# A change to a kernel

A Trainium2 kernel in raw Bass. Each change is traced through the code before it is run; then its result is given, and at the end why.

## The kernel

This version passes the check below. Parts that the changes do not touch are left out, as marked.

~~~python
from contextlib import ExitStack
import concourse.bass as bass
from concourse import mybir
F32 = mybir.dt.float32
F32R = mybir.dt.float32r
I32 = mybir.dt.int32
ALU = mybir.AluOpType
ACT = mybir.ActivationFunctionType
AX = mybir.AxisListType
P = 128
D = 512
B = 8
S = 512
T = B * S
NT = T // P
H = 16
HD = 32
LAT = 128
E = 16
FI = 256
SI = 1024
NTILE = (2 * T - E) // P + E
NROW = NTILE * P
EPS = 1e-5
SCALE = 1.0 / (HD ** 0.5)
class Plan:
    ENGINES = ("tensor", "vector", "scalar", "gpsimd", "sync")
    def __init__(self, new_sem):
        self.new_sem = new_sem
        self.queue = {e: [] for e in self.ENGINES}
        self.sem = {e: new_sem("s_" + e) for e in self.ENGINES}
        self.count = {e: 0 for e in self.ENGINES}
        self.dma_sem = {}
        self.dma_count = {}
        self.at = {}
    def op(self, engine, fn, waits=(), done=None):
        self.queue[engine].append((fn, tuple(waits), done is not None and (self.sem[engine], 1)))
        if done is not None:
            self.count[engine] += 1
            self.at[done] = (self.sem[engine], self.count[engine])
    def dma(self, engine, sem, copies, waits=(), done=None):
        if sem not in self.dma_sem:
            self.dma_sem[sem] = self.new_sem("d_" + sem)
            self.dma_count[sem] = 0
        for n, fn in enumerate(copies):
            self.queue[engine].append((fn, tuple(waits) if n == 0 else (), (self.dma_sem[sem], 16)))
            self.dma_count[sem] += 16
        if done is not None:
            self.at[done] = (self.dma_sem[sem], self.dma_count[sem])
    def last(self, name):
        out = []
        for e in ("tensor", "vector", "scalar", "gpsimd"):
            if self.count[e]:
                self.at[f"{name} {e}"] = (self.sem[e], self.count[e])
                out.append(f"{name} {e}")
        for s, c in self.dma_count.items():
            self.at[f"{name} {s}"] = (self.dma_sem[s], c)
            out.append(f"{name} {s}")
        return out
    def run(self, engine, eng):
        reached = {}
        for fn, waits, inc in self.queue[engine]:
            for w in waits:
                if w is None:
                    continue
# ... lines 66 to 70 left out
            if inc:
                ins.then_inc(*inc)
class Ring:
    def __init__(self, n):
        self.n, self.k, self.held = n, 0, [None] * n
    def next(self, reader):
        i = self.k % self.n
        self.k += 1
        before, self.held[i] = self.held[i], reader
        return i, before
class Carve:
    def __init__(self, room):
        self.room, self.at = room, 0
    def __call__(self, shape, dtype=F32):
        size = 1
        for d in shape[1:]:
# ... lines 87 to 96 left out
def placer(nc, stack, tag):
    n = [0]
    def place(shape, dtype=F32):
        n[0] += 1
        return stack.enter_context(nc.sbuf_tensor(f"{tag}{n[0]}", shape, dtype))[:]
    return place
def variance(pl, tag, mv, w, waits):
    pl.op("vector", lambda e: e.tensor_scalar(w[:, 0, :], mv[:, :, 1], EPS, None, ALU.add), waits, f"{tag} ve")
def root(pl, tag, w):
    pl.op("scalar", lambda e: e.activation(w[:, 1, :], w[:, 0, :], ACT.Sqrt), [f"{tag} ve"], f"{tag} sq")
def inverse_root(pl, tag, w):
    ve, s0, r0, t, r = (w[:, i, :] for i in range(5))
    pl.op("vector", lambda e: e.reciprocal(r0, s0), [f"{tag} sq"], f"{tag} r0")
    pl.op("vector", lambda e: e.tensor_tensor(t, r0, r0, ALU.mult), [f"{tag} r0"], f"{tag} t1")
    pl.op("vector", lambda e: e.tensor_tensor(t, t, ve, ALU.mult), [f"{tag} t1"], f"{tag} t2")
    pl.op("vector", lambda e: e.tensor_scalar(t, t, -0.5, 1.5, ALU.mult, ALU.add), [f"{tag} t2"], f"{tag} t3")
    pl.op("vector", lambda e: e.tensor_tensor(r, r0, t, ALU.mult), [f"{tag} t3"], f"{tag} rstd")
def offset(pl, tag, mv, w):
    pl.op("vector", lambda e: e.scalar_tensor_tensor(out=w[:, 3, :], in0=mv[:, :, 0], scalar=-1.0, in1=w[:, 4, :],
                                                     op0=ALU.mult, op1=ALU.mult), [f"{tag} rstd"], f"{tag} off")
def nested(pl, waits, engines):
    for n in engines:
        pl.queue[n].append((lambda e: e.nop(), tuple(waits), False))
def loader(pl):
    def raw(a):
        return a.bitcast(F32) if a.dtype == F32R else a
    def load(eng, sem, pairs, done, waits=()):
        pl.dma(eng, sem, [lambda e, o=o, i=i: e.dma_start(raw(o), raw(i)) for o, i in pairs], waits, done)
    return load
def program(nc, ins, out):
    x_d = ins["L0_attn_x"].rearrange("b (t p) d -> b p t d", p=P)
    out_d = out.rearrange("b s d -> (b s) d")
    dram = lambda n, shape: nc.dram_tensor(n, shape, F32).ap()
    x1_d, h_d, sh_d = (dram(n, [T, D]) for n in ("x1_scratch", "h_scratch", "sh_scratch"))
    yp_d = dram("yp_scratch", [NROW, D])
    id_d = dram("id_scratch", [NTILE, P])
    hT_d = dram("hT_scratch", [B, P, 4, S])
    kq_d = dram("kq_scratch", [3, P, 4, S])
    with ExitStack() as ctx:
        pl = Plan(lambda name: ctx.enter_context(nc.semaphore(name)))
        sb = lambda n, s: ctx.enter_context(nc.sbuf_tensor(n, s, F32))
        ident = sb("ident", [P, P])
        lg = sb("lg", [P, NT, E])
        banks = [ctx.enter_context(nc.psum_tensor(f"bank{i}", [P, S], F32)) for i in range(8)]
        pl.dma("sync", "ident", [lambda e: e.dma_start(ident[:], ins["c_ident"])], done="ident")
        with ExitStack() as st:
            tail = attention(pl, ins, placer(nc, st, "a"), banks, ident, lg, x_d, x1_d, h_d, hT_d, kq_d)
        with ExitStack() as st:
            parts = feed_forward(pl, ins, placer(nc, st, "f"), banks, ident, lg, tail, out_d, h_d, hT_d, sh_d, id_d, yp_d)
        with ExitStack() as st:
            combine(pl, placer(nc, st, "c"), x1_d, yp_d, out_d, *parts)
        nested(pl, pl.last("end"), ["sync"])
        block = ctx.enter_context(nc.Block())
        @block.tensor
        def _(e):
            pl.run("tensor", e)
        @block.vector
        def _(e):
            pl.run("vector", e)
        @block.scalar
        def _(e):
            pl.run("scalar", e)
        @block.gpsimd
        def _(e):
            pl.run("gpsimd", e)
        @block.sync
        def _(e):
            pl.run("sync", e)
def attention(pl, ins, tile, banks, ident, lg, x_d, x1_d, h_d, hT_d, kq_d):
    NG = 4
    NU = B * NG
    NP = 8
    RS = 3
# ... lines 170 to 172 left out
    KR = tile([P, 2, 4, S], F32R)
    pt = tile([P, NP, S])
    QR = tile([P, 2, 2, S], F32R)
# ... lines 176 to 198 left out
    mv = tile([P, 4, 2])
    rw = tile([P, 5, 4])
# ... lines 201 to 207 left out
    mx = tile([P, 4, 4])
# ... lines 209 to 212 left out
    SC, MX, MS, CT = banks[0:2], banks[2:5], banks[5:7], banks[7]
    ms, mxr, scr, ptr = Ring(2), Ring(3), Ring(2), Ring(NP)
    load = loader(pl)
# ... lines 216 to 234 left out
    def front_load(b):
        if b < B:
            load("sync", "x", [(xt[:], x_d[b])], f"x {b}", [f"xT {b - 1}"])
# ... lines 238 to 247 left out
        def apply(half):
            if half == 0:
                inverse_root(pl, t, rw)
                offset(pl, t, mv, rw)
            for i in (2 * half, 2 * half + 1):
                pl.op("scalar", lambda e, i=i: e.activation(xt[:, i, :], xt[:, i, :], ACT.Identity, bias=rw[:, 3, i:i + 1],
                                                            scale=rw[:, 4, i:i + 1]), [f"{t} off"], f"xn {b} {i}")
# ... lines 255 to 257 left out
        m, free = ms.next(ev)
# ... lines 259 to 265 left out
        w, bias, dst = {"kv": (wdkv, bdkv, ckv), "q": (wdq, bdq, cq), "r": (wr, br, krq)}[what]
        n = 2 * HD if what == "r" else LAT
        ev = f"c{what} {b}"
        m, free = ms.next(ev)
# ... lines 270 to 280 left out
        used = [f"stack {NG * (b - 2) + 3}", f"KR {b - 2}"] if b >= 2 else []
# ... lines 282 to 288 left out
    def front_v(b, i):
        ev = f"v {b} {i}"
        m, free = ms.next(ev)
        mm = f"v {b} mm" if i == 3 else f"vm {b} {i}"
        pl.op("tensor", lambda e: e.matmul(MS[m][:], ckv[:, i * P:(i + 1) * P], wuv[:], start=True, stop=True),
              [free, f"ckv {b}", "w2"], mm)
        pl.op("scalar", lambda e: e.copy(v[:, b % 2, i, :], MS[m][:]),
              [mm] + ([f"pv {NG * (b - 2) + 3} 3"] if b >= 2 else []), ev)
    def stack(u):
        b, g, z = u // NG, u % NG, u % RS
        y = b % 2
        def half(n, what, w, c, bias):
            ev = f"{what}lo {u}"
            mm = f"U {u} mm" if what == "q" else f"Uk {u}"
# ... lines 303 to 321 left out
    def top(u, j, i):
        z = u % RS
        m, free = mxr.next(f"mx {u} {j} {i}")
        pl.op("tensor", lambda e: e.matmul(MX[m][:], Qc[:, z, j, i * P:(i + 1) * P], Kc[:, z, j, :], start=True, stop=True),
              [free, f"stack {u}"], f"mxm {u} {j} {i}")
        pl.op("vector", lambda e: e.tensor_reduce(mx[:, i, j:j + 1], MX[m][:], AX.X, ALU.max),
              [f"mxm {u} {j} {i}", u and f"mtp {u - 1}" or None], f"mx {u} {j} {i}")
    def top_rows(u):
        b = u // NG
        m, free = ms.next(f"m {u}")
        for i in range(4):
            pl.op("tensor", lambda e, i=i: e.transpose(MS[m][0:4, i * P:(i + 1) * P], mx[:, i, :], ident[:]),
                  [free, f"mx {u} 3 3"], f"mtp {u}" if i == 3 else None)
        pl.op("scalar", lambda e: e.mul(QR[64:68, b % 2, u % 2, :], MS[m][0:4, :], -1.0),
              [f"mtp {u}", u >= 2 and f"sc {u - 2} 3 3" or None], f"m {u}")
# ... lines 337 to 339 left out
        m, free = scr.next(f"ex {u} {i} {j}")
        last = f"sc {u} {i} {j}"
# ... lines 342 to 345 left out
        p, used = ptr.next((f"pv {u} {i}", f"ac {u} {max(i, 1)} {j}"))
# ... lines 347 to 362 left out
    def normalise(u):
        b, g = u // NG, u % NG
        def total():
            m, free = ms.next(f"rd {u}")
            for j in range(4):
                pl.op("tensor", lambda e, j=j: e.matmul(MS[m][HD * j:HD * j + HD, :], ones[:], acc[:, j, :], start=True, stop=True),
                      [free, f"ac {u} 3 {j}", "ones"], f"den {u}" if j == 3 else None)
            pl.op("scalar", lambda e: e.copy(rden, MS[m][:]), [f"den {u}", u and f"cx {u - 1}" or None], f"rd {u}")
        def part(n):
            cut = slice(n * P, (n + 1) * P)
            pl.op("vector", lambda e: e.reciprocal(rden[:, cut], rden[:, cut]), [f"rd {u}"], f"rden {u} {n}")
            if n == 3:
                pl.op("gpsimd", lambda e: e.tensor_tensor(ctxT[:, g, :], ctxT[:, g, :], rden, ALU.mult),
                      [f"ctxc {u}", f"rden {u} {n}"], f"cx {u}")
        return [total] + [lambda n=n: part(n) for n in range(4)]
    def keep(u):
        b, g = u // NG, u % NG
        pl.op("scalar", lambda e: e.copy(ctxT[:, g, :], CT[:]), [f"pv {u} 3", b and f"o {b - 1}" or None], f"ctxc {u}")
    def project(b, i):
        ev = f"y {b} {i}"
        m, free = ms.next(ev)
# ... lines 384 to 392 left out
    def again(b):
        old = [f"x1s {b - 1}", f"h {b - 1} 3"] if b else ["KR sel 1"]
        load("sync", "x2", [(xb[:], x_d[b])], f"x2 {b}", old)
# ... lines 396 to 425 left out
        m, free = ms.next(ev)
# ... lines 427 to 434 left out
        m, free = ms.next(f"lg {b}")
# ... lines 436 to 442 left out
    def after(b):
        return ([lambda i=i: project(b, i) for i in range(4)], norm(b, 0), norm(b, 1),
                [lambda k=k: turn(b, k) for k in range(4)] + [lambda: route(b)])
    def before(b):
        return ([lambda k=k: front_transpose(b, k) for k in range(4)],
                [lambda w=w: front_proj(b, w) for w in ("kv", "q", "r")], [lambda i=i: front_v(b, i) for i in range(4)])
    def mixed(a, b):
        out = []
        for i in range(max(len(a), len(b))):
            out += a[i:i + 1] + b[i:i + 1]
        return out
# ... lines 454 to 464 left out
    m, free = ms.next("bias")
# ... lines 466 to 475 left out
    for u in range(NU):
# ... lines 477 to 489 left out
        for step in range(16):
            i, j = divmod(step, 4)
            scores(u, i, j)
            while nt < len(tops) and nt < (step + 1) * 16 // 14:
                top(u + 1, *tops[nt])
                nt += 1
            if j == 3 and i:
                values(u, i - 1)
            if step == 1 and u:
                values(u - 1, 3)
                keep(u - 1)
            if step == 14 and tops:
                top_rows(u + 1)
            while nf < len(fill) and step and nf * 15 < len(fill) * step:
                fill[nf]()
                nf += 1
    values(NU - 1, 3)
    keep(NU - 1)
    again(B - 1)
    return normalise(NU - 1) + sum(after(B - 1), [])
def feed_forward(pl, ins, tile, banks, ident, lg, tail, out_d, h_d, hT_d, sh_d, id_d, yp_d):
    NH = 2
    FIRST = 4
    LATER = 6
    LAST = NTILE - 1
    su = tile([P, 4, SI])
    hT = tile([P, NH, 4, S])
    sd = tile([P, 8, D])
    aT = tile([P, 8, S])
    ar = tile([P, 2, S])
    so = tile([P, 2, D])
    wup = tile([P, E, 4, FI])
    wdn = tile([P, E, 2, D])
    te = tile([1, NTILE + 1], I32)
    sl1 = tile([P, NT], I32)
    sl2 = tile([P, NT], I32)
    g1 = tile([P, NT])
    g2 = tile([P, NT])
    tok = tile([P, NT])
    ids = tile([NTILE, P])
    idx = tile([P, NTILE], I32)
    UP, DN, TR, T2 = banks[0:2], banks[2:4], (banks[4], banks[7]), banks[5:7]
    upr, dnr, arr, sor, htr = Ring(2), Ring(2), Ring(2), Ring(2), Ring(NH)
    load = loader(pl)
    shv = sh_d.rearrange("(t p) d -> t p d", p=P)
    ypv = yp_d.rearrange("(t p) d -> t p d", p=P)
    last_scores, last_values = f"sc {4 * B - 1} 3 3", f"pv {4 * B - 1} 3"
    over = [f"lg {B - 1}", f"x1s {B - 1}", f"h2s {B - 1}", f"hTs {B - 1}"]
    slot = {}
    def fetch(b):
        if b < B:
            slot[b], used = htr.next(f"up {b} 7")
            load("sync", f"hT{slot[b]}", [(hT[:, slot[b], :, :], hT_d[b])], f"hT2 {b}",
                 [used or (f"pv {4 * B - 5} 3", last_values)[slot[b]], f"hTs {b}"])
    def shared(b, beside, take, rate=1):
        def step():
            for _ in range(rate):
                if beside:
                    beside.pop(0)()
        start = {0: [last_values, f"ac {4 * B - 1} 3 3", f"ex {4 * B - 1} 3 3", f"mx {4 * B - 1} 3 3"],
                 FIRST: [f"ed {LAST}", f"ear {LAST}", f"yo {LAST}"]}.get(b, [])
        for i in range(8):
            m, free = upr.next(f"ar {b} {i}")
            for k in range(4):
                pl.op("tensor", lambda e, m=m, i=i, k=k: e.matmul(UP[m][:], su[:, k, i * P:(i + 1) * P], hT[:, slot[b], k, :],
                                                                  start=k == 0, stop=k == 3),
                      [free, f"hT2 {b}", "su"] + start, f"up {b} {i}" if k == 3 else None)
            r, used = arr.next(f"aT {b} {i}")
            pl.op("scalar", lambda e, m=m, r=r: e.activation(ar[:, r, :], UP[m][:], ACT.Relu),
                  [f"up {b} {i}", used] + start, f"ar {b} {i}")
            pl.op("scalar", lambda e, r=r, i=i: e.activation(aT[:, i, :], ar[:, r, :], ACT.Square),
                  [f"ar {b} {i}", b and f"dn {b - 1} 3" or None], f"aT {b} {i}")
            step()
        fetch(b + NH)
        for i in range(4):
            m, free = dnr.next(f"so {b} {i}")
            for k in range(8):
                pl.op("tensor", lambda e, m=m, i=i, k=k: e.matmul(DN[m][:], aT[:, k, i * P:(i + 1) * P], sd[:, k, :],
                                                                  start=k == 0, stop=k == 7),
                      [free, f"aT {b} {k}", "sd"], f"dn {b} {i}" if k == 7 else None)
            take(b, i, DN[m])
            step()
    def store(b, i, bank):
        r, used = sor.next(f"sos {b} {i}")
        pl.op("scalar", lambda e: e.copy(so[:, r, :], bank[:]), [f"dn {b} {i}", used], f"so {b} {i}")
        load("sync", f"sos{r}", [(shv[4 * b + i], so[:, r, :])], f"sos {b} {i}", [f"so {b} {i}"])
    w_in = lambda n, e_: ins[n][e_].rearrange("(k p) n -> p k n", p=P)
    load("sync", "su", [(su[:], ins["L0_ffn_shared_up"].rearrange("(k p) n -> p k n", p=P))], "su",
         [f"r {B - 1}", f"xT {B - 1}"])
    fetch(0)
    load("sync", "sd", [(sd[:], ins["L0_ffn_shared_down"].rearrange("(k p) n -> p k n", p=P))], "sd", [last_scores])
    fetch(1)
    for f in tail[0:5]:
        f()
    early, late = choose(pl, ins, wdn[:, LATER:, :, :].rearrange("p e k n -> p (e k n)"), load, lg, TR, te, sl1, sl2, g1, g2,
                         over)
    def prepare():
        load("sync", "wdn", [(wdn[:, e_, :, :], w_in("L0_ffn_w_down", e_)) for e_ in range(LATER)], "wdn first", over)
        load("sync", "tok", [(tok, ins["c_tok"])], "tok", over)
        pl.op("gpsimd", lambda e: e.memset(ids, 0.0), over, "ids 0")
        load("sync", "ids0", [(id_d, ids)], "ids zero", ["ids 0"])
        early()
    beside = tail[5:] + [prepare]
    shared(0, beside, store, 2)
    load("sync", "wup", [(wup[:, e_, :, :], w_in("L0_ffn_w_up", e_)) for e_ in range(E)], "wup",
         [last_scores, f"stack {4 * B - 1}", f"cx {4 * B - 1}"])
    beside += [lambda: None] * (9 - len(beside)) + [late]
    shared(1, beside, store)
    load("sync", "wdn2", [(wdn[:, e_, :, :], w_in("L0_ffn_w_down", e_)) for e_ in range(LATER, E)], "wdn", ["sl2", "wdn first"])
    flat = id_d.rearrange("t (p o) -> (t p) o", o=1)
    for t in range(NT):
        pl.dma("gpsimd", "idp", [
            lambda e, t=t, sl=sl: e.indirect_dma_start(flat, bass.IndirectOffsetOnAxis(sl[:, t:t + 1], 0), tok[:, t:t + 1], None)
            for sl in (sl1, sl2)], ["tok", "sl1", "sl2", "ids zero"], f"idp {t}")
    for b in range(2, FIRST):
        shared(b, beside, store)
    for f in beside:
        f()
    load("sync", "ids1", [(ids, id_d)], "ids", [f"idp {NT - 1}"])
    pl.op("tensor", lambda e: e.transpose(T2[0][:, 0:NTILE], ids, ident[0:NTILE, 0:NTILE]), ["ids"] + over, "idT")
    pl.op("vector", lambda e: e.tensor_copy(idx, T2[0][:, 0:NTILE]), ["idT"], "idx")
    b = FIRST - 1
    experts(pl, ident, load, h_d, idx, ypv, wup, wdn, te, TR, T2, UP, DN, aT, ar, so, sor,
            ["idx", f"ar {b} 7", f"aT {b} 7", f"dn {b} 3", f"so {b} 3"])
    return load, shared, FIRST, shv, sl1, sl2, g1, g2
def choose(pl, ins, room, load, lg, TR, te, sl1, sl2, g1, g2, over):
    n = [0]
    prev = list(over)
    def vec(fn, waits=(), done=None):
        name = done or f"choose {n[0]}"
        n[0] += 1
        pl.op("vector", fn, prev + list(waits), name)
        prev[:] = [name]
    room = Carve(room)
    tile = lambda name, shape, rows=P: room([rows] + shape)
    sc, s, msk, eq, oh1, oh2, A, cum, cu2, tmp = (tile(f"b{i}", [NT, E]) for i in range(10))
    tot = tile("tot", [NT, E])
    gs = tile("gs", [NT, 4])
    gm = tile("gm", [NT, 4])
    p4 = [tile(f"p4{i}", [NT * 4, 2]) for i in range(2)]
    q4 = [tile(f"q4{i}", [NT * 4]) for i in range(3)]
    mx = tile("mx", [NT])
    den = tile("den", [NT])
    nte = tile("nte", [2, E])
    cst = tile("cst", [E])
    low = tile("low", [4, 4])
    upp = tile("upp", [4, 4])
    k128 = tile("k128", [NT])
    tid = tile("tid", [NTILE + 1])
    big = tile("big", [E * NT])
    tbig = tile("tbig", [NTILE + 1, E], 1)
    eb = tile("eb", [E])
    tri = tile("tri", [P])
    onesf = tile("onesf", [P])
    tef = tile("tef", [NTILE + 1], 1)
    ntv = tile("ntv", [E])
    shp = [P, NT, E]
    flat = lambda a: a[:].rearrange("p t e -> p (t e)")
    def early():
        pl.op("gpsimd", lambda e: e.memset(onesf[:], 1.0), over, "onesf")
        load("sync", "cc", [(eb[:], ins["L0_ffn_e_bias"].partition_broadcast(P)), (tri[:], ins["c_tri"]),
                            (cst[:], ins["c_desc"].partition_broadcast(P)),
                            (low[:], ins["c_low"].rearrange("a b -> (a b)").partition_broadcast(P).rearrange("p (a b) -> p a b", b=4)),
                            (upp[:], ins["c_upp"].rearrange("a b -> (a b)").partition_broadcast(P).rearrange("p (a b) -> p a b", b=4)),
                            (k128[:], ins["c_k128"].partition_broadcast(P)),
                            (tid[:], ins["c_tid"].partition_broadcast(P))], "cc", over)
        pl.op("scalar", lambda e: e.activation(sc[:], lg[:], ACT.Sigmoid), prev, "sig")
        vec(lambda e: e.tensor_tensor(s[:], sc[:], eb[:].unsqueeze(1).broadcast_to(shp), ALU.add), ["sig", "cc"])
        pr = s[:].rearrange("p t (g h c) -> p (t g) h c", g=4, c=2)
        vec(lambda e: e.tensor_tensor(p4[0][:], pr[:, :, :, 0], pr[:, :, :, 1], ALU.max))
        vec(lambda e: e.tensor_tensor(p4[1][:], pr[:, :, :, 0], pr[:, :, :, 1], ALU.min))
        vec(lambda e: e.tensor_tensor(q4[0][:], p4[0][:, :, 0], p4[0][:, :, 1], ALU.max))
        vec(lambda e: e.tensor_tensor(q4[1][:], p4[0][:, :, 0], p4[0][:, :, 1], ALU.min))
        vec(lambda e: e.tensor_tensor(q4[2][:], p4[1][:, :, 0], p4[1][:, :, 1], ALU.max))
        vec(lambda e: e.tensor_tensor(q4[1][:], q4[1][:], q4[2][:], ALU.max))
        vec(lambda e: e.tensor_tensor(gs[:].rearrange("p t g -> p (t g)"), q4[0][:], q4[1][:], ALU.add))
        s44 = [P, NT, 4, 4]
        t4 = tmp[:].rearrange("p t (i j) -> p t i j", j=4)
        e4 = eq[:].rearrange("p t (i j) -> p t i j", j=4)
        gi = gs[:].unsqueeze(3).broadcast_to(s44)
        gj = gs[:].unsqueeze(2).broadcast_to(s44)
        vec(lambda e: e.tensor_tensor(t4, gj, gi, ALU.is_gt))
        vec(lambda e: e.tensor_tensor(e4, gj, gi, ALU.is_ge))
        vec(lambda e: e.tensor_tensor(t4, t4, upp[:].unsqueeze(1).broadcast_to(s44), ALU.mult))
        vec(lambda e: e.tensor_tensor(e4, e4, low[:].unsqueeze(1).broadcast_to(s44), ALU.mult))
        vec(lambda e: e.tensor_tensor(t4, t4, e4, ALU.add))
        vec(lambda e: e.tensor_reduce(gm[:], t4, AX.X, ALU.add))
        vec(lambda e: e.tensor_scalar(gm[:], gm[:], 1.5, None, ALU.is_lt))
        vec(lambda e: e.tensor_tensor(msk[:].rearrange("p t (g c) -> p t g c", c=4), s[:].rearrange("p t (g c) -> p t g c", c=4),
                                      gm[:].unsqueeze(3).broadcast_to(s44), ALU.mult))
        for oh, g in ((oh1, g1), (oh2, g2)):
            vec(lambda e: e.tensor_reduce(mx[:], msk[:], AX.X, ALU.max))
            vec(lambda e: e.tensor_tensor(eq[:], msk[:], mx[:].unsqueeze(2).broadcast_to(shp), ALU.is_equal))
            vec(lambda e: e.tensor_tensor(eq[:], eq[:], cst[:].unsqueeze(1).broadcast_to(shp), ALU.mult))
            vec(lambda e: e.tensor_reduce(mx[:], eq[:], AX.X, ALU.max))
            vec(lambda e, oh=oh: e.tensor_tensor(oh[:], eq[:], mx[:].unsqueeze(2).broadcast_to(shp), ALU.is_equal))
            vec(lambda e, oh=oh: e.tensor_tensor(tmp[:], oh[:], sc[:], ALU.mult))
            vec(lambda e, g=g: e.tensor_reduce(g[:], tmp[:], AX.X, ALU.add))
            if oh is oh1:
                vec(lambda e: e.scalar_tensor_tensor(out=msk[:], in0=oh1[:], scalar=-3.0e38, in1=msk[:], op0=ALU.mult, op1=ALU.add))
        vec(lambda e: e.tensor_tensor(den[:], g1[:], g2[:], ALU.add))
        vec(lambda e: e.tensor_scalar(den[:], den[:], 1e-20, None, ALU.add))
        vec(lambda e: e.reciprocal(den[:], den[:]))
        vec(lambda e: e.tensor_tensor(g1[:], g1[:], den[:], ALU.mult))
        vec(lambda e: e.tensor_tensor(g2[:], g2[:], den[:], ALU.mult), done="weights")
        vec(lambda e: e.tensor_tensor(A[:], oh1[:], oh2[:], ALU.add), done="A")
    def late():
        m0, m1 = 0, 1
        pl.op("tensor", lambda e: e.matmul(TR[m0][:], tri[:], flat(A), start=True, stop=True), ["A", "cc", f"ctxc {4 * B - 1}", f"mx {4 * B - 1} 3 3"], "prefix mm")
        pl.op("tensor", lambda e: e.matmul(TR[m1][:], onesf[:], flat(A), start=True, stop=True), ["A", "onesf"], "total mm")
        vec(lambda e: e.tensor_copy(flat(tot), TR[m1][:]), ["total mm"], "total")
        a, c = cum, cu2
        vec(lambda e: e.tensor_copy(flat(cum), flat(tot)))
        for sh in (1, 2, 4, 8, 16):
# ... lines 704 to 707 left out
        vec(lambda e: e.tensor_tensor(bv, a[:, NT - 1, :].unsqueeze(2).broadcast_to([P, E, NT]),
                                      k128[:].unsqueeze(1).broadcast_to([P, E, NT]), ALU.is_gt))
        x, y = 0, 1
        vec(lambda e: e.tensor_reduce(ntv[:], bv, AX.X, ALU.add))
        vec(lambda e: e.tensor_copy(nte[:, 0, :], ntv[:]))
        for sh in (1, 2, 4, 8):
            vec(lambda e, x=x, y=y, sh=sh: e.tensor_tensor(nte[:, y, sh:], nte[:, x, sh:], nte[:, x, :E - sh], ALU.add))
            vec(lambda e, x=x, y=y, sh=sh: e.tensor_copy(nte[:, y, :sh], nte[:, x, :sh]))
            x, y = y, x
        s1 = [1, NTILE + 1, E]
        vec(lambda e: e.tensor_tensor(tbig[:], nte[0:1, x, :].unsqueeze(1).broadcast_to(s1),
                                      tid[0:1, :].unsqueeze(2).broadcast_to(s1), ALU.is_le))
        vec(lambda e: e.tensor_reduce(tef[:], tbig[:], AX.X, ALU.add))
        vec(lambda e: e.tensor_scalar(tef[:], tef[:], float(E - 1), float(4 * FI), ALU.min, ALU.mult))
        vec(lambda e: e.tensor_copy(te[:], tef[:]), done="te")
        vec(lambda e: e.tensor_tensor(nte[:, y, :], nte[:, x, :], ntv[:], ALU.subtract))
        vec(lambda e: e.tensor_scalar(nte[:, y, :], nte[:, y, :], float(P), None, ALU.mult))
        vec(lambda e: e.tensor_tensor(flat(a), flat(a), flat(tot), ALU.subtract))
        vec(lambda e: e.tensor_tensor(a[:], a[:], nte[:, y, :].unsqueeze(1).broadcast_to(shp), ALU.add))
        vec(lambda e: e.tensor_tensor(flat(a), flat(a), TR[m0][:], ALU.add), ["prefix mm"], "prefix")
        for oh, sl, nm in ((oh1, sl1, "sl1"), (oh2, sl2, "sl2")):
            vec(lambda e, oh=oh: e.tensor_tensor(tmp[:], oh[:], a[:], ALU.mult))
            vec(lambda e: e.tensor_reduce(mx[:], tmp[:], AX.X, ALU.add))
            vec(lambda e, sl=sl: e.tensor_copy(sl[:], mx[:]), done=nm)
    return early, late
def experts(pl, ident, load, h_d, idx, ypv, wup, wdn, te, TR, T2, UP, DN, room, ar, yo, yor, before):
    ht, htr = room[:, 0:3, :], Ring(3)
    hTt = room[:, 3:5, :]
    aT = room[:, 5, :].rearrange("p (z f) -> p z f", z=2)
    av = ar[:, :, FI:]
    ar = ar[:, :, 0:FI]
    hbuf = {}
    def fetch(i):
        k, used = htr.next(f"eT {i}")
        hbuf[i] = k
        pl.dma("gpsimd", f"ht{k}", [
            lambda e: e.indirect_dma_start(ht[:, k, :], None, h_d, bass.IndirectOffsetOnAxis(idx[:, i:i + 1], 0))],
            [used] + (before if i < 3 else []), f"ht {i}")
    for i in range(3):
        fetch(i)
    wu = wup[:].rearrange("p e k n -> p (e k n)")
    wd = wdn[:].rearrange("p e k n -> p (e k n)")
    reg = {}
    def turn(i):
        z = i % 2
        for k in range(4):
            pl.op("tensor", lambda e, k=k: e.transpose(TR[z][:, k * P:(k + 1) * P], ht[:, hbuf[i], k * P:(k + 1) * P], ident[:]),
                  [f"ht {i}", f"hTt {i - 2}" if i >= 2 else "prefix"], f"eT {i}" if k == 3 else None)
        pl.op("scalar", lambda e: e.copy(hTt[:, z, :], TR[z][:]), [f"eT {i}", f"eu {i - 2}" if i >= 2 else None], f"hTt {i}")
        if i + 3 < NTILE:
            fetch(i + 3)
    def up(i):
        z = i % 2
        def go(e, k):
            if k == 0:
                reg[i] = e.value_load(te[0:1, i:i + 1], min_val=0, max_val=(E - 1) * 4 * FI)
            return e.matmul(UP[z][:, 0:FI], hTt[:, z, k * P:(k + 1) * P], wu[:, bass.ds(reg[i] + k * FI, FI)],
                            start=k == 0, stop=k == 3)
# ... lines 766 to 772 left out
    def turn2(i):
        z = i % 2
        for k in range(2):
            pl.op("tensor", lambda e, k=k: e.transpose(T2[z][:, k * P:(k + 1) * P], av[:, z, k * P:(k + 1) * P], ident[:]),
                  [f"eav {i}", f"eaT {i - 2}" if i >= 2 else "idx"], f"eT2 {i}" if k == 1 else None)
        pl.op("vector", lambda e: e.tensor_copy(aT[:, z, :], T2[z][:, 0:FI]), [f"eT2 {i}", f"ed {i - 2}" if i >= 2 else None], f"eaT {i}")
    def down(i):
        z = i % 2
        for k in range(2):
            pl.op("tensor", lambda e, k=k: e.matmul(DN[z][:], aT[:, z, k * P:(k + 1) * P], wd[:, bass.ds(reg[i] + k * D, D)],
                                                    start=k == 0, stop=k == 1),
                  [f"eaT {i}", "wdn", f"yo {i - 2}" if i >= 2 else None], f"ed {i}" if k == 1 else None)
        r, used = yor.next(f"yps {i}")
        pl.op("scalar", lambda e: e.copy(yo[:, r, :], DN[z][:]), [f"ed {i}", used], f"yo {i}")
        load("sync", f"yps{r}", [(ypv[i], yo[:, r, :])], f"yps {i}", [f"yo {i}"])
    for i in range(NTILE + 3):
        if i < NTILE:
            turn(i)
        if 0 <= i - 1 < NTILE:
            up(i - 1)
        if 0 <= i - 2 < NTILE:
            turn2(i - 2)
        if 0 <= i - 3 < NTILE:
            down(i - 3)
def combine(pl, tile, x1_d, yp_d, out_d, load, shared, first, shv, sl1, sl2, g1, g2):
    R = 8
    over = [f"ed {NTILE - 1}", f"yps {NTILE - 2}", f"yps {NTILE - 1}"]
    tile([P, 9 * 4 * S])
    ya, yc, x1, sh = (tile([P, R, D]) for _ in range(4))
    stats = tile([P, R, 6])
    mv = tile([P, R, 1, 2])
    rw = tile([P, R, 5, 1])
    x1v = x1_d.rearrange("(t p) d -> t p d", p=P)
    outv = out_d.rearrange("(t p) d -> t p d", p=P)
    early = 4 * first
    order = []
    for b in range(first, B):
        order += list(range(4 * (b - first), 4 * (b - first) + 4)) + list(range(4 * b, 4 * b + 4))
    place = {t: n for n, t in enumerate(order)}
    def gather(n):
        if n >= NT:
            return
        t, z = order[n], n % R
        old = over + ([f"cs {order[n - R]}"] if n >= R else [])
        for w, sl in ((ya, sl1), (yc, sl2)):
            pl.dma("gpsimd", f"cg{z}", [lambda e, w=w, sl=sl: e.indirect_dma_start(
                w[:, z, :], None, yp_d, bass.IndirectOffsetOnAxis(sl[:, t:t + 1], 0))], old, f"cg {t}")
        load("sync", f"cx{z}", [(x1[:, z, :], x1v[t])], f"cxl {t}", old)
        if t < early:
            load("sync", f"csh{z}", [(sh[:, z, :], shv[t])], f"csh {t}", old)
    def add(t, base, ready):
        z = place[t] % R
        for w, g, src, before, name in ((ya, g1, base, [ready, f"cg {t}"], f"cf {t}"), (yc, g2, sh[:, z, :], [f"cf {t}"], f"cf2 {t}")):
            old = [f"cs {order[place[t] - R]}"] if place[t] >= R else over
            pl.op("vector", lambda e, w=w, g=g, src=src: e.scalar_tensor_tensor(
                out=sh[:, z, :], in0=w[:, z, :], scalar=g[:, t:t + 1], in1=src, op0=ALU.mult, op1=ALU.add), before + old, name)
        pl.op("vector", lambda e: e.bn_stats(stats[:, z, :], sh[:, z, :]), [f"cf2 {t}"], f"cst {t}")
        pl.op("vector", lambda e: e.bn_aggr(mv[:, z, 0, :], stats[:, z, :]), [f"cst {t}"], f"cmv {t}")
        variance(pl, f"c{t}", mv[:, z], rw[:, z], [f"cmv {t}"])
    def finish(t):
        z = place[t] % R
        root(pl, f"c{t}", rw[:, z])
        inverse_root(pl, f"c{t}", rw[:, z])
        pl.op("vector", lambda e: e.tensor_scalar(sh[:, z, :], sh[:, z, :], mv[:, z, 0, 0:1], rw[:, z, 4, 0:1],
                                                  ALU.subtract, ALU.mult), [f"c{t} rstd"], f"cn {t}")
        pl.op("vector", lambda e: e.tensor_tensor(x1[:, z, :], x1[:, z, :], sh[:, z, :], ALU.add),
              [f"cn {t}", f"cxl {t}"], f"co {t}")
        load("sync", f"cs{z}", [(outv[t], x1[:, z, :])], f"cs {t}", [f"co {t}"])
    for n in range(R):
        gather(n)
    late = []
    def settle():
        for t in late:
            finish(t)
            gather(place[t] + R)
        late.clear()
    def take(b, i, bank):
        t = 4 * b + i
        settle()
        add(t, bank[:], f"dn {b} {i}")
        pl.at[f"so {b} {i}"] = pl.at[f"cf {t}"]
        late.append(t)
    def early_tile(t):
        settle()
        add(t, sh[:, place[t] % R, :], f"csh {t}")
        late.append(t)
    for b in range(first, B):
        beside = [settle] + [lambda t=t: early_tile(t) for t in range(4 * (b - first), 4 * (b - first) + 4)]
        shared(b, [f for s in beside for f in (s, lambda: None)][0:-1], take)
    settle()
_INS = ["L0_attn_x", "L0_attn_W_DKV", "L0_attn_b_DKV", "L0_attn_W_DQ", "L0_attn_b_DQ", "L0_attn_W_UK", "L0_attn_b_UK",
        "L0_attn_W_UV", "L0_attn_b_UV", "L0_attn_W_UQ", "L0_attn_b_UQ", "L0_attn_W_KR", "L0_attn_b_KR", "L0_attn_W_QR",
        "L0_attn_b_QR", "L0_attn_W_O", "L0_attn_b_O", "L0_ffn_e_bias", "L0_ffn_w_up",
        "L0_ffn_w_down", "L0_ffn_shared_up", "L0_ffn_shared_down"]
def _constants():
    import math
    import numpy as np
    pos = np.arange(S, dtype=np.float32)[:, None]
    div = np.exp(np.arange(0, HD, 2, dtype=np.float32) * np.float32(-math.log(10000.0) / HD))
    pe = np.zeros((S, HD), np.float32)
    pe[:, 0::2] = np.sin(pos * div)
    pe[:, 1::2] = np.cos(pos * div)
    one = np.ones((4, 4), np.float32)
    return {
        "c_ident": np.eye(P, dtype=np.float32),
        "c_pe": np.ascontiguousarray(pe.T),
        "c_tri": np.triu(np.ones((P, P), np.float32), 1),
        "c_desc": np.arange(E, 0, -1).astype(np.float32),
        "c_low": np.tril(one, -1),
        "c_upp": np.triu(one, 1),
        "c_k128": (P * np.arange(NT)).astype(np.float32),
        "c_tok": np.arange(T, dtype=np.float32).reshape(NT, P).T.copy(),
        "c_sel": np.ascontiguousarray(np.broadcast_to(np.eye(4, dtype=np.float32)[:, :, None], (4, 4, S))),
        "c_tid": np.arange(NTILE + 1).astype(np.float32),
    }
def kernel(**inputs):
    import numpy as np
    import concourse.bacc as bacc
    from concourse.bass_utils import run_bass_kernel_spmd
    nc = bacc.Bacc("TRN2", target_bir_lowering=False, num_devices=1)
    given = {n: np.ascontiguousarray(inputs[n]) for n in _INS}
    given["c_rwT"] = np.ascontiguousarray(np.asarray(inputs["L0_ffn_router_weight"]).T)
    for n in ("L0_attn_b_UK", "L0_attn_b_UQ", "L0_attn_b_UV"):
        given[n] = np.ascontiguousarray(given[n].reshape(D // P, P).T)
    given.update(_constants())
    arrays, aps = {}, {}
    for n, a in given.items():
        arrays[f"in_{n}"] = a
        aps[n] = nc.dram_tensor(f"in_{n}", a.shape, mybir.dt.from_np(a.dtype), kind="ExternalInput").ap()
    out = nc.dram_tensor("out_0", (B, S, D), F32, kind="ExternalOutput").ap()
    program(nc, aps, out)
    r = run_bass_kernel_spmd(nc, [arrays], core_ids=[0])
    return r.results[0]["out_0"]
~~~

## The check

Each version is built for the chip and then run in the instruction-level simulator with its race detector on. The run must end, and the outputs must be finite and agree with the reference within bounds. A version can fail by a data race, a semaphore race, a deadlock, NaN or inf, wrong values, a read of memory that it has not written, or a refusal by the build. The simulator fills memory that was never written with NaN and refuses most reads of bytes that still belong to an earlier tile.

## Change 1, to the kernel above

~~~diff
--- before.py
+++ after.py
@@ -129,7 +129,6 @@
     dram = lambda n, shape: nc.dram_tensor(n, shape, F32).ap()
     x1_d, h_d, sh_d = (dram(n, [T, D]) for n in ("x1_scratch", "h_scratch", "sh_scratch"))
     yp_d = dram("yp_scratch", [NROW, D])
-    id_d = dram("id_scratch", [NTILE, P])
     hT_d = dram("hT_scratch", [B, P, 4, S])
     kq_d = dram("kq_scratch", [3, P, 4, S])
     with ExitStack() as ctx:
@@ -142,7 +141,7 @@
         with ExitStack() as st:
             tail = attention(pl, ins, placer(nc, st, "a"), banks, ident, lg, x_d, x1_d, h_d, hT_d, kq_d)
         with ExitStack() as st:
-            parts = feed_forward(pl, ins, placer(nc, st, "f"), banks, ident, lg, tail, out_d, h_d, hT_d, sh_d, id_d, yp_d)
+            parts = feed_forward(pl, ins, placer(nc, st, "f"), banks, ident, lg, tail, out_d, h_d, hT_d, sh_d, yp_d)
         with ExitStack() as st:
             combine(pl, placer(nc, st, "c"), x1_d, yp_d, out_d, *parts)
         nested(pl, pl.last("end"), ["sync"])
@@ -507,10 +506,11 @@
     keep(NU - 1)
     again(B - 1)
     return normalise(NU - 1) + sum(after(B - 1), [])
-def feed_forward(pl, ins, tile, banks, ident, lg, tail, out_d, h_d, hT_d, sh_d, id_d, yp_d):
+def feed_forward(pl, ins, tile, banks, ident, lg, tail, out_d, h_d, hT_d, sh_d, yp_d):
     NH = 2
-    FIRST = 4
+    FIRST = 3
     LATER = 6
+    ROOM = 13
     LAST = NTILE - 1
     su = tile([P, 4, SI])
     hT = tile([P, NH, 4, S])
@@ -526,7 +526,8 @@
     g1 = tile([P, NT])
     g2 = tile([P, NT])
     tok = tile([P, NT])
-    ids = tile([NTILE, P])
+    row = tile([P, P])
+    slots = [(tile([P, NT]), tile([P, NT])) for _ in range(2)]
     idx = tile([P, NTILE], I32)
     UP, DN, TR, T2 = banks[0:2], banks[2:4], (banks[4], banks[7]), banks[5:7]
     upr, dnr, arr, sor, htr = Ring(2), Ring(2), Ring(2), Ring(2), Ring(NH)
@@ -537,7 +538,7 @@
     over = [f"lg {B - 1}", f"x1s {B - 1}", f"h2s {B - 1}", f"hTs {B - 1}"]
     slot = {}
     def fetch(b):
-        if b < B:
+        if b < FIRST:
             slot[b], used = htr.next(f"up {b} 7")
             load("sync", f"hT{slot[b]}", [(hT[:, slot[b], :, :], hT_d[b])], f"hT2 {b}",
                  [used or (f"pv {4 * B - 5} 3", last_values)[slot[b]], f"hTs {b}"])
@@ -546,8 +547,7 @@
             for _ in range(rate):
                 if beside:
                     beside.pop(0)()
-        start = {0: [last_values, f"ac {4 * B - 1} 3 3", f"ex {4 * B - 1} 3 3", f"mx {4 * B - 1} 3 3"],
-                 FIRST: [f"ed {LAST}", f"ear {LAST}", f"yo {LAST}"]}.get(b, [])
+        start = [last_values, f"ac {4 * B - 1} 3 3", f"ex {4 * B - 1} 3 3", f"mx {4 * B - 1} 3 3"] if b == 0 else []
         for i in range(8):
             m, free = upr.next(f"ar {b} {i}")
             for k in range(4):
@@ -581,38 +581,53 @@
     fetch(1)
     for f in tail[0:5]:
         f()
-    early, late = choose(pl, ins, wdn[:, LATER:, :, :].rearrange("p e k n -> p (e k n)"), load, lg, TR, te, sl1, sl2, g1, g2,
+    early, late = choose(pl, ins, wdn[:, LATER:, :, :].rearrange("p e k n -> p (e k n)"), load, lg, TR, te, sl1, sl2, slots, g1, g2,
                          over)
     def prepare():
         load("sync", "wdn", [(wdn[:, e_, :, :], w_in("L0_ffn_w_down", e_)) for e_ in range(LATER)], "wdn first", over)
-        load("sync", "tok", [(tok, ins["c_tok"])], "tok", over)
-        pl.op("gpsimd", lambda e: e.memset(ids, 0.0), over, "ids 0")
-        load("sync", "ids0", [(id_d, ids)], "ids zero", ["ids 0"])
+        load("sync", "tok", [(tok, ins["c_tok"]), (row, ins["c_row"].partition_broadcast(P))], "tok", over)
         early()
     beside = tail[5:] + [prepare]
     shared(0, beside, store, 2)
     load("sync", "wup", [(wup[:, e_, :, :], w_in("L0_ffn_w_up", e_)) for e_ in range(E)], "wup",
          [last_scores, f"stack {4 * B - 1}", f"cx {4 * B - 1}"])
-    beside += [lambda: None] * (9 - len(beside)) + [late]
+    beside += [lambda: None] * (7 - len(beside)) + [late]
     shared(1, beside, store)
-    load("sync", "wdn2", [(wdn[:, e_, :, :], w_in("L0_ffn_w_down", e_)) for e_ in range(LATER, E)], "wdn", ["sl2", "wdn first"])
-    flat = id_d.rearrange("t (p o) -> (t p) o", o=1)
-    for t in range(NT):
-        pl.dma("gpsimd", "idp", [
-            lambda e, t=t, sl=sl: e.indirect_dma_start(flat, bass.IndirectOffsetOnAxis(sl[:, t:t + 1], 0), tok[:, t:t + 1], None)
-            for sl in (sl1, sl2)], ["tok", "sl1", "sl2", "ids zero"], f"idp {t}")
+    load("sync", "wdn2", [(wdn[:, e_, :, :], w_in("L0_ffn_w_down", e_)) for e_ in range(LATER, ROOM)], "wdn most", ["slots", "wdn first"])
+    space = wdn[:, ROOM:, :, :].rearrange("p e k n -> p (e k n)")
+    width = P + NTILE
+    deep = 14
+    made = []
+    def spread(n):
+        t, c = divmod(n, 2)
+        q, w = slots[c]
+        at = n % deep * width
+        lhs, rhs = space[:, at:at + P], space[:, at + P:at + width]
+        used = f"inv {n - deep}" if n >= deep else None
+        pl.op("vector", lambda e: e.tensor_scalar(lhs, row, w[:, t:t + 1], None, ALU.is_equal), ["slots", "tok", used], f"one {n}")
+        pl.op("vector", lambda e: e.tensor_scalar(rhs, row[:, 0:NTILE], q[:, t:t + 1], tok[:, t:t + 1], ALU.is_equal, ALU.mult),
+              ["slots", "tok", used], f"two {n}")
+        made.append(lambda: pl.op("tensor", lambda e: e.matmul(T2[0][:, 0:NTILE], lhs, rhs, start=n == 0, stop=n == 2 * NT - 1),
+                                  [f"one {n}", f"two {n}"] + over, f"inv {n}"))
+    def invert(first, last):
+        for f in made:
+            f()
+        made.clear()
+        for n in range(first, min(last, 2 * NT)):
+            spread(n)
+    beside += [lambda n=n: invert(n, n + deep // 2) for n in range(0, 2 * NT + deep // 2, deep // 2)]
     for b in range(2, FIRST):
         shared(b, beside, store)
     for f in beside:
         f()
-    load("sync", "ids1", [(ids, id_d)], "ids", [f"idp {NT - 1}"])
-    pl.op("tensor", lambda e: e.transpose(T2[0][:, 0:NTILE], ids, ident[0:NTILE, 0:NTILE]), ["ids"] + over, "idT")
-    pl.op("vector", lambda e: e.tensor_copy(idx, T2[0][:, 0:NTILE]), ["idT"], "idx")
+    load("sync", "wdn3", [(wdn[:, e_, :, :], w_in("L0_ffn_w_down", e_)) for e_ in range(ROOM, E)], "wdn", [f"inv {2 * NT - 1}", "wdn most"])
+    pl.op("vector", lambda e: e.tensor_copy(idx, T2[0][:, 0:NTILE]), [f"inv {2 * NT - 1}"], "idx")
     b = FIRST - 1
     experts(pl, ident, load, h_d, idx, ypv, wup, wdn, te, TR, T2, UP, DN, aT, ar, so, sor,
             ["idx", f"ar {b} 7", f"aT {b} 7", f"dn {b} 3", f"so {b} 3"])
-    return load, shared, FIRST, shv, sl1, sl2, g1, g2
-def choose(pl, ins, room, load, lg, TR, te, sl1, sl2, g1, g2, over):
+    load("sync", "hT0", [(hT[:, 0, :, :], hT_d[FIRST])], f"hT2 {FIRST}", [f"up {FIRST - 1} 7", f"hTs {FIRST}"])
+    return load, FIRST, su, sd, hT, shv, hT_d, UP, DN, sl1, sl2, g1, g2
+def choose(pl, ins, room, load, lg, TR, te, sl1, sl2, slots, g1, g2, over):
     n = [0]
     prev = list(over)
     def vec(fn, waits=(), done=None):
@@ -630,6 +645,7 @@
     q4 = [tile(f"q4{i}", [NT * 4]) for i in range(3)]
     mx = tile("mx", [NT])
     den = tile("den", [NT])
+    whole = tile("whole", [NT]).bitcast(I32)
     nte = tile("nte", [2, E])
     cst = tile("cst", [E])
     low = tile("low", [4, 4])
@@ -729,6 +745,18 @@
             vec(lambda e, oh=oh: e.tensor_tensor(tmp[:], oh[:], a[:], ALU.mult))
             vec(lambda e: e.tensor_reduce(mx[:], tmp[:], AX.X, ALU.add))
             vec(lambda e, sl=sl: e.tensor_copy(sl[:], mx[:]), done=nm)
+        for (q, r), sl in zip(slots, (sl1, sl2)):
+            vec(lambda e, sl=sl: e.tensor_copy(mx[:], sl[:]))
+            vec(lambda e: e.tensor_scalar(den[:], mx[:], 1.0 / P, 0.5 / P - 0.5, ALU.mult, ALU.add))
+            vec(lambda e: e.tensor_copy(whole[:], den[:]))
+            vec(lambda e, q=q: e.tensor_copy(q, whole[:]))
+            vec(lambda e, q=q, r=r: e.scalar_tensor_tensor(out=r, in0=q, scalar=-float(P), in1=mx[:], op0=ALU.mult, op1=ALU.add))
+            vec(lambda e, r=r: e.tensor_scalar(den[:], r, float(P), None, ALU.is_ge))
+            vec(lambda e, r=r: e.tensor_scalar(mx[:], r, 0.0, None, ALU.is_lt))
+            vec(lambda e: e.tensor_tensor(den[:], den[:], mx[:], ALU.subtract))
+            vec(lambda e, q=q: e.tensor_tensor(q, q, den[:], ALU.add))
+            vec(lambda e, r=r: e.scalar_tensor_tensor(out=r, in0=den[:], scalar=-float(P), in1=r, op0=ALU.mult, op1=ALU.add))
+        pl.at["slots"] = pl.at[prev[0]]
     return early, late
 def experts(pl, ident, load, h_d, idx, ypv, wup, wdn, te, TR, T2, UP, DN, room, ar, yo, yor, before):
     ht, htr = room[:, 0:3, :], Ring(3)
@@ -794,21 +822,49 @@
             turn2(i - 2)
         if 0 <= i - 3 < NTILE:
             down(i - 3)
-def combine(pl, tile, x1_d, yp_d, out_d, load, shared, first, shv, sl1, sl2, g1, g2):
+def combine(pl, tile, x1_d, yp_d, out_d, load, first, su, sd, hT, shv, hT_d, UP, DN, sl1, sl2, g1, g2):
     R = 8
-    over = [f"ed {NTILE - 1}", f"yps {NTILE - 2}", f"yps {NTILE - 1}"]
-    tile([P, 9 * 4 * S])
+    LAST = NTILE - 1
+    over = [f"ed {LAST}", f"yps {LAST - 1}", f"yps {LAST}"]
+    sul = tile([P, 4, SI], F32R)
+    raw = tile([P, 4, S])
+    hTh = tile([P, 4, S], F32R)
+    sdl = tile([P, 8, D], F32R)
+    aTh = tile([P, 8, S], F32R)
+    ar = tile([P, 2, S])
+    sq = tile([P, 2, S])
+    suh = tile([P, 4, SI], F32R)
+    sdh = tile([P, 8, D], F32R)
+    hTl = tile([P, 4, S], F32R)
+    aTl = tile([P, 8, S], F32R)
     ya, yc, x1, sh = (tile([P, R, D]) for _ in range(4))
     stats = tile([P, R, 6])
     mv = tile([P, R, 1, 2])
     rw = tile([P, R, 5, 1])
     x1v = x1_d.rearrange("(t p) d -> t p d", p=P)
     outv = out_d.rearrange("(t p) d -> t p d", p=P)
+    upr, dnr, arr = Ring(2), Ring(2), Ring(2)
     early = 4 * first
+    cuts = [early * n // (B - first) for n in range(B - first + 1)]
+    before = {b: list(range(cuts[b - first], cuts[b - first + 1])) for b in range(first, B)}
     order = []
     for b in range(first, B):
-        order += list(range(4 * (b - first), 4 * (b - first) + 4)) + list(range(4 * b, 4 * b + 4))
+        order += before[b] + list(range(4 * b, 4 * b + 4))
     place = {t: n for n, t in enumerate(order)}
+    def split(name, high, low, whole, waits):
+        pl.op("scalar", lambda e: e.copy(high, whole), waits, f"{name} high")
+        pl.op("vector", lambda e: e.tensor_tensor(low, whole, high, ALU.subtract), [f"{name} high"], f"{name} low")
+    def split_h(b):
+        if b > first and b < B:
+            load("sync", "hT0", [(raw, hT_d[b])], f"hT2 {b}", [f"h{b - 1} {k} low" for k in range(4)])
+        for k in range(4):
+            split(f"h{b} {k}", hTh[:, k, :], hTl[:, k, :], (raw if b > first else hT[:, 0])[:, k, :],
+                  [f"hT2 {b}", f"up {b - 1} 7" if b > first else f"ed {LAST}"])
+    def split_up(i):
+        cut = slice(i * P, (i + 1) * P)
+        split(f"su {i}", suh[:, :, cut], sul[:, :, cut], su[:, :, cut], ["su", f"ed {LAST}"])
+    def split_down(k):
+        split(f"sd {k}", sdh[:, k, :], sdl[:, k, :], sd[:, k, :], ["sd", f"ed {LAST}"])
     def gather(n):
         if n >= NT:
             return
@@ -822,43 +878,88 @@
             load("sync", f"csh{z}", [(sh[:, z, :], shv[t])], f"csh {t}", old)
     def add(t, base, ready):
         z = place[t] % R
-        for w, g, src, before, name in ((ya, g1, base, [ready, f"cg {t}"], f"cf {t}"), (yc, g2, sh[:, z, :], [f"cf {t}"], f"cf2 {t}")):
+        for w, g, src, wait, name in ((ya, g1, base, [ready, f"cg {t}"], f"cf {t}"), (yc, g2, sh[:, z, :], [f"cf {t}"], f"cf2 {t}")):
             old = [f"cs {order[place[t] - R]}"] if place[t] >= R else over
             pl.op("vector", lambda e, w=w, g=g, src=src: e.scalar_tensor_tensor(
-                out=sh[:, z, :], in0=w[:, z, :], scalar=g[:, t:t + 1], in1=src, op0=ALU.mult, op1=ALU.add), before + old, name)
+                out=sh[:, z, :], in0=w[:, z, :], scalar=g[:, t:t + 1], in1=src, op0=ALU.mult, op1=ALU.add), wait + old, name)
         pl.op("vector", lambda e: e.bn_stats(stats[:, z, :], sh[:, z, :]), [f"cf2 {t}"], f"cst {t}")
         pl.op("vector", lambda e: e.bn_aggr(mv[:, z, 0, :], stats[:, z, :]), [f"cst {t}"], f"cmv {t}")
         variance(pl, f"c{t}", mv[:, z], rw[:, z], [f"cmv {t}"])
-    def finish(t):
+    def scale(t):
         z = place[t] % R
         root(pl, f"c{t}", rw[:, z])
         inverse_root(pl, f"c{t}", rw[:, z])
-        pl.op("vector", lambda e: e.tensor_scalar(sh[:, z, :], sh[:, z, :], mv[:, z, 0, 0:1], rw[:, z, 4, 0:1],
-                                                  ALU.subtract, ALU.mult), [f"c{t} rstd"], f"cn {t}")
+        offset(pl, f"c{t}", mv[:, z], rw[:, z])
+    def finish(t):
+        z = place[t] % R
+        pl.op("scalar", lambda e: e.activation(sh[:, z, :], sh[:, z, :], ACT.Identity, bias=rw[:, z, 3, 0:1], scale=rw[:, z, 4, 0:1]),
+              [f"c{t} off"], f"cn {t}")
         pl.op("vector", lambda e: e.tensor_tensor(x1[:, z, :], x1[:, z, :], sh[:, z, :], ALU.add),
               [f"cn {t}", f"cxl {t}"], f"co {t}")
         load("sync", f"cs{z}", [(outv[t], x1[:, z, :])], f"cs {t}", [f"co {t}"])
+        gather(place[t] + R)
+    added, scaled = [], []
+    def settle():
+        for t in scaled:
+            finish(t)
+        scaled[:] = added
+        for t in added:
+            scale(t)
+        added.clear()
+    def products(bank, left, right, waits, done):
+        n = 0
+        total = 3 * len(left)
+        for a, c in ((0, 0), (0, 1), (1, 0)):
+            for k in range(len(left)):
+                pl.op("tensor", lambda e, a=a, c=c, k=k, n=n: e.matmul(bank[:], left[k][a], right[k][c], start=n == 0, stop=n == total - 1),
+                      waits(a, c, k), done if n == total - 1 else None)
+                n += 1
+    def shared(b):
+        side = list(before[b])
+        for i in range(8):
+            if b == first:
+                if i + 1 < 8:
+                    split_up(i + 1)
+                split_down(i)
+            m, free = upr.next(f"ar {b} {i}")
+            cut = slice(i * P, (i + 1) * P)
+            word = ("high", "low")
+            products(UP[m], [(suh[:, k, cut], sul[:, k, cut]) for k in range(4)], [(hTh[:, k, :], hTl[:, k, :]) for k in range(4)],
+                     lambda a, c, k: [free, f"su {i} {word[a]}", f"h{b} {k} {word[c]}"] + ([f"ear {LAST}", f"yo {LAST}"] if b == first else []),
+                     f"up {b} {i}")
+            r, used = arr.next(f"sq {b} {i}")
+            pl.op("scalar", lambda e, m=m, r=r: e.activation(ar[:, r, :], UP[m][:], ACT.Relu), [f"up {b} {i}", used, f"ed {LAST}"], f"ar {b} {i}")
+            old = [f"dn {b - 1} 3"] if b > first else []
+            q = i % 2
+            last = f"aT{b} {i - 2} low" if i >= 2 else b > first and f"aT{b - 1} {i + 6} low" or None
+            pl.op("scalar", lambda e, r=r, i=i: e.activation(aTh[:, i, :], ar[:, r, :], ACT.Square), [f"ar {b} {i}"] + old, f"aT{b} {i} high")
+            pl.op("scalar", lambda e, r=r, q=q: e.activation(sq[:, q, :], ar[:, r, :], ACT.Square), [f"ar {b} {i}", last], f"sq {b} {i}")
+            pl.op("vector", lambda e, q=q, i=i: e.tensor_tensor(aTl[:, i, :], sq[:, q, :], aTh[:, i, :], ALU.subtract),
+                  [f"sq {b} {i}", f"aT{b} {i} high"] + old, f"aT{b} {i} low")
+            settle()
+            if i % 2 and side:
+                t = side.pop(0)
+                add(t, sh[:, place[t] % R, :], f"csh {t}")
+                added.append(t)
+        if b + 1 < B:
+            split_h(b + 1)
+        for i in range(4):
+            m, free = dnr.next(f"so {b} {i}")
+            cut = slice(i * P, (i + 1) * P)
+            products(DN[m], [(aTh[:, k, cut], aTl[:, k, cut]) for k in range(8)], [(sdh[:, k, :], sdl[:, k, :]) for k in range(8)],
+                     lambda a, c, k: [free, f"aT{b} {k} {word[a]}", f"sd {k} {word[c]}"], f"dn {b} {i}")
+            settle()
+            t = 4 * b + i
+            add(t, DN[m][:], f"dn {b} {i}")
+            pl.at[f"so {b} {i}"] = pl.at[f"cf {t}"]
+            added.append(t)
     for n in range(R):
         gather(n)
-    late = []
-    def settle():
-        for t in late:
-            finish(t)
-            gather(place[t] + R)
-        late.clear()
-    def take(b, i, bank):
-        t = 4 * b + i
-        settle()
-        add(t, bank[:], f"dn {b} {i}")
-        pl.at[f"so {b} {i}"] = pl.at[f"cf {t}"]
-        late.append(t)
-    def early_tile(t):
-        settle()
-        add(t, sh[:, place[t] % R, :], f"csh {t}")
-        late.append(t)
+    split_h(first)
+    split_up(0)
     for b in range(first, B):
-        beside = [settle] + [lambda t=t: early_tile(t) for t in range(4 * (b - first), 4 * (b - first) + 4)]
-        shared(b, [f for s in beside for f in (s, lambda: None)][0:-1], take)
+        shared(b)
+    settle()
     settle()
 _INS = ["L0_attn_x", "L0_attn_W_DKV", "L0_attn_b_DKV", "L0_attn_W_DQ", "L0_attn_b_DQ", "L0_attn_W_UK", "L0_attn_b_UK",
         "L0_attn_W_UV", "L0_attn_b_UV", "L0_attn_W_UQ", "L0_attn_b_UQ", "L0_attn_W_KR", "L0_attn_b_KR", "L0_attn_W_QR",
@@ -882,6 +983,7 @@
         "c_upp": np.triu(one, 1),
         "c_k128": (P * np.arange(NT)).astype(np.float32),
         "c_tok": np.arange(T, dtype=np.float32).reshape(NT, P).T.copy(),
+        "c_row": np.arange(P, dtype=np.float32),
         "c_sel": np.ascontiguousarray(np.broadcast_to(np.eye(4, dtype=np.float32)[:, :, None], (4, 4, S))),
         "c_tid": np.arange(NTILE + 1).astype(np.float32),
     }
~~~

### Trace

1. Hunks in order.
- `id_d` is dropped from `program` and its calls.
- `FIRST` goes 4→3, and `ROOM = 13` is added.
- `ids` is replaced by `row` [P,P] and four `slots` tiles [P,32].
- `fetch` covers only b<3, and the `FIRST` entry of `start` goes.
- `prepare` loads `tok` and `row` on semaphore `tok`.
- `late` moves two steps earlier; `wdn2` loads experts 6–12.
- The DRAM scatter becomes 64 one-hot matmuls into `T2[0]` (bank 5), with operands in `wdn[:, 13:]`.
- `wdn3` loads experts 13–15, and `hT_d[3]` goes into `hT[:, 0]` on `hT0`.
- `choose` adds `whole` and splits each slot into tile `q` and row `r`.
- `combine` replaces the skip tile with eleven tiles and has its own `shared` with high/low float32r products on banks 0–3.
- `finish` moves the normalisation to ScalarE; constant `c_row` is added.

2. Space. `feed_forward` in floats: 18432 + `wup` 16384 + `wdn` 16384 = 51200. Add `te` 80, five [P,32] tiles 160, `row` 128, `slots` 128, `idx` 79 (NTILE = 63+16 = 79), `ident` 128 and `lg` 512. The sum is 52415 floats = 209660 B against about 212992 B, so it fits. `combine` takes 32768 + 16384 + 104 = 49256 floats, below 51200, so `sl1`, `sl2`, `g1`, `g2` survive.

3. Slot split. `den = sl/128 + 0.5/128 − 0.5`. For sl=5 this is −0.457, q=0, r=5. For sl=130 it is 0.52: truncation gives q=0, r=130, and `is_ge` corrects to q=1, r=2; rounding gives q=1 directly. For sl=10111 it is 78.496, q=78, r=127. The matmul sums `lhs[tok,p]·rhs[tok,tile]`, one nonzero term per filled slot and zero for empty ones, which equals the old zero-filled table transposed.

4. `space` holds 3072 floats; `deep * width` = 14·207 = 2898 fits. The carve in `choose` reaches about 9230 floats from expert 6, so `space` (offset 7168 on) overlaps `big`, `tbig`, `eb`, `tri`, `onesf`, `tef`, `ntv`. Are they dead? `spread` waits `"slots"`, the last link of the `vec` chain, and that chain waited `"prefix mm"` and `"total mm"`. Slot reuse: n=14 waits `inv 0`, n=63 waits `inv 49`. `wdn3` waits `inv 63`, and `down` waits `"wdn"`, which now names `wdn3`, itself behind `"wdn most"`.

5. `invert` list: `range(0, 71, 7)` gives 11 entries, popped in the 12 steps of `shared(2)`. `invert(63,70)` flushes 56–62 and spreads 63; `invert(70,77)` flushes 63. Every `inv n−14` is queued before the vector op that waits on it, so no cycle forms. Bank 5: matmuls wait `over` (`lg 7`), `shared` uses banks 0–3 only, `start=n == 0` opens one group, and `turn2` waits `"idx"` before reuse.

6. `hT0`. Slots: b=0→0, 1→1, 2→0. The new load waits `up 2 7`, the last reader of slot 0, which itself followed the wait on `hT2 2`. Later loads into `raw` wait `h{b-1} k low` for all four k, so one DMA is in flight per count.

7. Overlay. The removed `tile([P, 9 * 4 * S])` is 18432 floats, exactly `su+hT+sd+aT+ar+so`, and both stacks start at one address. Offsets in floats:
- `sul` 0–4096 = `su`; `raw` = `hT[:,0]`; `hTh` = `hT[:,1]`; `sdl` = `sd`.
- `aTh` 12288–16384 = `aT`; `ar` = `ar`; `sq` 17408–18432 = `so`.
- `suh`, `sdh`, `hTl`, `aTl` lie in `wup`; `ya` onward lies in `wup`/`wdn`.

`sul` and `sdl` overwrite their source cut in place, after `high` has read it, and no later op reads that cut as `su` or `sd`. The `high` copies wait `ed 78`, and matmuls complete in order per the Trainium skill's "TensorE: Matmul & The Clock Gate", which covers the `wup` readers. `aTh`, `ar`, `aTl` follow `ar b i`, which waits `ed 78`. `ya`, `yc`, `x1`, `sh` wait `over`.

8. `sq` over `so`. In `experts`, `so` is `yo`, read by `load("sync", f"yps{r}", [(ypv[i], yo[:, r, :])], ...)`. `sor` has advanced 12 times, so tile 78 uses slot 0 and tile 77 slot 1. Of the stores, `yo 78` waits only `yps 76`. The old `combine` never wrote these bytes. Is the first write ordered after `yps 78`? The writer is `activation(sq[:, q, :], ...)` with `[f"ar {b} {i}", last]`; for b=3 and i=0,1 `last` is None. Its ancestors:
- `ar 3 0` waits `up 3 0` and `ed 78`.
- `up 3 0` waits `su 0`/`h3 k` halves, `ear 78`, `yo 78`. `yo 78` is the producer of the store's data, not the store's completion.
- The ScalarE queue before it holds `h3 k high`, `su 0/1 high`, `sd 0 high`, waiting `hT2 3`, `su`, `sd`, `ed 78`.
- The VectorE queue holds only the `low` ops; the first `add`, which carries `over`, comes at i=1 after `sq 3 1`.
- `gather` waits `over` on gpsimd and sync, but nothing above depends on it.

One link is left: `hT2 3` is issued on sync after `yps 78`. It signals another semaphore. The Trainium skill's "DMA: Bandwidth & Descriptors" says completion is not FIFO per issuing engine and that the ordering an author has is the completion semaphore, though it grants that within one ring a completed later descriptor implies earlier reads finished. No semaphore edge therefore joins the DMA read of `so[:,0]` to the write of `sq[:,0]`, nor `yps 77` to `sq 3 1`.

9. Rings in the new `shared`. `ar` slot reuse waits `sq b i−2`, which follows `aT high` on ScalarE's counter. `sq` reuse waits `aT low` two back, across b through `aT{b-1} {i+6} low`. `aTh`/`aTl` wait `dn b−1 3`; `hTh` waits `up b−1 7`. `DN` first use follows the tensor wait on `yo 78`; later `so b i` maps to `cf t`.

10. Order: `cuts` = 0,2,4,7,9,12, at most three side tiles for four odd i, and `add` follows `order`. A tile finishes two `settle` calls after `add`, well before place n+8 waits on its `cs`; two final calls drain both lists. `offset` shapes are [P,1], and `rw` reuse sits behind `cs`. The new engines touch PSUM only from TensorE, ScalarE and VectorE, with one PSUM input each. The Trainium skill does not say whether VectorE takes a float32r input beside a float32 one. `run` and the rest of `up` are partly left out.

11. Weighing. No build refusal, deadlock or wrong index follows from the printed lines. The one open fault is step 8: the first two `sq` writes land on `so` with no wait on `yps 77` or `yps 78`, on every schedule. A pass would need the detector to credit same-queue order between `yps 78` and `hT2 3`. The version is expected to fail with a data race at `sq 3 0`.

Verdict before the run: it fails with a data race (chance of passing: 25 in 100).

### Result

The version passed the check.

## Why change 1 passed

A near version read memory that it had not written, or went out of bounds:

~~~text
RuntimeError: Attempt to read data for sbuf tensor c2 (id: 72) accessed memory that's potentially conflicting with
  - f2 (line 101, 
~~~

From that version to this one:

~~~diff
--- before.py
+++ after.py
@@ -627,5 +627,5 @@
             ["idx", f"ar {b} 7", f"aT {b} 7", f"dn {b} 3", f"so {b} 3"])
     load("sync", "hT0", [(hT[:, 0, :, :], hT_d[FIRST])], f"hT2 {FIRST}", [f"up {FIRST - 1} 7", f"hTs {FIRST}"])
-    return load, FIRST, shv, hT_d, UP, DN, sl1, sl2, g1, g2
+    return load, FIRST, su, sd, hT, shv, hT_d, UP, DN, sl1, sl2, g1, g2
 def choose(pl, ins, room, load, lg, TR, te, sl1, sl2, slots, g1, g2, over):
     n = [0]
@@ -823,5 +823,5 @@
         if 0 <= i - 3 < NTILE:
             down(i - 3)
-def combine(pl, tile, x1_d, yp_d, out_d, load, first, shv, hT_d, UP, DN, sl1, sl2, g1, g2):
+def combine(pl, tile, x1_d, yp_d, out_d, load, first, su, sd, hT, shv, hT_d, UP, DN, sl1, sl2, g1, g2):
     R = 8
     LAST = NTILE - 1
@@ -859,12 +859,11 @@
             load("sync", "hT0", [(raw, hT_d[b])], f"hT2 {b}", [f"h{b - 1} {k} low" for k in range(4)])
         for k in range(4):
-            split(f"h{b} {k}", hTh[:, k, :], hTl[:, k, :], raw[:, k, :],
+            split(f"h{b} {k}", hTh[:, k, :], hTl[:, k, :], (raw if b > first else hT[:, 0])[:, k, :],
                   [f"hT2 {b}", f"up {b - 1} 7" if b > first else f"ed {LAST}"])
     def split_up(i):
         cut = slice(i * P, (i + 1) * P)
-        split(f"su {i}", suh[:, :, cut], sul[:, :, cut], ins_su[:, :, cut], ["su", f"ed {LAST}"])
+        split(f"su {i}", suh[:, :, cut], sul[:, :, cut], su[:, :, cut], ["su", f"ed {LAST}"])
     def split_down(k):
-        split(f"sd {k}", sdh[:, k, :], sdl[:, k, :], ins_sd[:, k, :], ["sd", f"ed {LAST}"])
-    ins_su, ins_sd = sul.bitcast(F32), sdl.bitcast(F32)
+        split(f"sd {k}", sdh[:, k, :], sdl[:, k, :], sd[:, k, :], ["sd", f"ed {LAST}"])
     def gather(n):
         if n >= NT:
~~~

The riskiest part is the overlay of `combine` on the tiles of `feed_forward`. Both `placer` stacks start at one address, so `sul` lies on `su`, `raw` (the second tile, `c2`) on `hT[:, 0]` (part of `f2`), and `sdl` on `sd`. The loads of those bytes were issued under the old names, for example `load("sync", "hT0", [(hT[:, 0, :, :], hT_d[FIRST])], ...)`.

The check's rule is that most reads of bytes still belonging to an earlier tile are refused. The near version read `raw[:, k, :]` for b = `first`, before anything had written `raw` under its own name. The message names that pair, `c2` against `f2`.

This version reads `(raw if b > first else hT[:, 0])`. It reads `raw` only after `load("sync", "hT0", [(raw, hT_d[b])], ...)` has written it. `split_up` and `split_down` likewise read `su` and `sd` instead of bitcasts of `sul` and `sdl`. Those two reads would likely have been refused next (not run).

The first writes of `sq` over `so` carry no wait on `yps 77` or `yps 78`. The detector did not flag them. It likely credited that `hT2 3` is issued after those stores on `sync` and is waited on by `h3 k high`. The pass settles nothing about the chip there.

The trace in hindsight. Step 8 went wrong: "No semaphore edge therefore joins the DMA read of `so[:,0]` to the write of `sq[:,0]`". Step 11 then called this a fault "on every schedule". No direct wait exists, but the step named the remaining link and dismissed it. That link is the `hT0` load, queued on `sync` after `yps 78`, with ScalarE waiting on `hT2 3` before `sq 3 0`.

The hazard is a write after a DMA read. The Trainium skill's "DMA: Bandwidth & Descriptors" states that on one queue of one DMA engine a completed later descriptor means earlier ones finished reading. It also states that a 128-partition transfer uses all 16 engines, and both transfers span 128 partitions. The warning the step relied on concerns unfinished writes and a later DMA that uses fewer engines than the earlier one, and neither is the case here.

Step 7 listed the aliases correctly but did not state under which name each first read is made. Step 2's total, 52415, recounts. The carve in step 4 recounts from the printed shapes to 9232 floats, so its "about 9230" holds.

To carry over. When new tiles overlay an earlier stack, check that each first read uses the name under which the bytes were written. Before calling an overwrite of a DMA's source a race, check whether the writer waits on a later 128-partition DMA from the same queue, since that case concerns finished reads and not finished writes.
